# A change to a kernel

A Trainium2 kernel in raw Bass. Each change is traced through the code before it is run; then its result is given, and at the end why.

## The inputs

The reference program's inputs, by name, type and shape:

~~~text
x: float32 [3125, 128]
src: int32 [53125]
dst: int32 [53125]
edge_attr_32: float32 [53125, 32]
L0_gnn_Wq: float32 [128, 128]
L0_gnn_bq: float32 [128]
L0_gnn_Wk: float32 [128, 128]
L0_gnn_bk: float32 [128]
L0_gnn_Wv: float32 [128, 128]
L0_gnn_bv: float32 [128]
L0_gnn_We: float32 [32, 8]
L0_gnn_be: float32 [8]
L0_gnn_Wo: float32 [128, 128]
L0_gnn_bo: float32 [128]
L1_gnn_W: float32 [128, 128]
L1_gnn_b: float32 [128]
~~~

## The kernel

This version passes the check below. Parts that the changes do not touch are left out, as marked.

~~~python
from contextlib import ExitStack
import numpy as np
import concourse.bass as bass
from concourse import mybir
F32 = mybir.dt.float32
BF16 = mybir.dt.bfloat16
F16 = mybir.dt.float16
I32 = mybir.dt.int32
ALU = mybir.AluOpType
ACT = mybir.ActivationFunctionType
AX_X = mybir.AxisListType.X
P = 128
N = 3125
NT = 25
NPAD = NT * P
E = 53125
T = 13
GE = P * T
GROUPS = -(-E // GE)
H = 8
DH = 16
D = 128
EF = 32
C = H * (DH + 1)
HT = H * T
BIG = -1.0e30
EPS_LN = 1e-5
ATANH_MAX = 1.0 - 1e-5
SERIES_BELOW = 0.125
HI, LO = 50, 64
PCH = 5
XB = 8
B1_FIRST = 6
QUADS = [(4 * k, min(4 * k + 4, NT)) for k in range(-(-NT // 4))]
CH = [(0, 4), (4, 8), (8, 12), (12, 13)]
OLD_ROWS = 2
NCH = len(CH)
TA = CH[2][1]
HALF = 7
TB = CH[2][0]
LASTCUT = 3
BUSY = (3, 4, 3, 3, 3)
TV = T - 2
class Steps:
    def __init__(self, nc, eng, sem, base):
        self.nc, self.eng, self.sem, self.base, self.k = nc, eng, sem, base, 0
    def mark(self, ins):
        self.k += 1
        ins.then_inc(self.sem, 1)
    def sync(self):
        self.eng.wait_ge(self.sem, self.base + self.k)
    def then(self, ins):
        self.mark(ins)
        self.eng.wait_ge(self.sem, self.base + self.k)
    def check(self, total):
        assert self.k == total, (self.k, total)
def wait_apart(eng, sem, value, passed):
    if not isinstance(value, int):
        value = eng.to_reg(value)
    eng.wait_ge(*passed)
    eng.wait_ge(sem, value)
NA = 11
NB = 5
N1 = 17
DG = GROUPS // 2
W = 32
T1 = T + 2
T2 = 2 * T - T1
MORE = T1 - T
CH2 = [(0, 4), (4, 8), (8, T2)]
HALF2 = 6
ROW0 = [min(max(round((t + 0.5) * P * N / E - W / 2), 0), P - W) for t in range(T1)]
EB = 512 // NT
ROWS = ROW0[-1] + W
CB = -(-ROWS // EB)
BANK_ROWS = [(max(ROWS - EB * (CB - k), 0), ROWS - EB * (CB - k - 1)) for k in range(CB)]
COVER = [min(t for t in range(T1) if ROW0[t] <= e0 and ROW0[t] + W >= e1) for e0, e1 in BANK_ROWS]
TOUCH = [[t for t in range(T1) if ROW0[t] < e1 and ROW0[t] + W > e0] for e0, e1 in BANK_ROWS]
COUNT_ORDER = [sorted([(k, t) for k in range(CB) for t in TOUCH[k] if max(t, COVER[k]) == now],
                      key=lambda kt: (kt[0], kt[1] != COVER[kt[0]], kt[1])) for now in range(T1)]
LAST = [[t for now in COUNT_ORDER for k, t in now if k == bank][-1] for bank in range(CB)]
FINISHED = [k for now in COUNT_ORDER for k, t in now if t == LAST[k]]
assert FINISHED == list(range(CB))
FREED = [1 + max(k for k in range(CB) if t in TOUCH[k]) for t in range(T1)]
ROUND = 12582912.0
SOON = NT // PCH - 1
SOON_NODES = SOON * PCH * P
LATE_GROUP = GROUPS - 5
SC = H + C + 1
TILES = GROUPS * T
DQ = 104
NE = 14
NN = 2
NE1 = 1
NN1 = 13
def rsqrt(link, y, v, t):
    nc_v = link.nc.vector
    then = link.then
    then(nc_v.tensor_scalar(y.bitcast(I32), v.bitcast(I32), 1, None, ALU.logical_shift_right))
    then(nc_v.tensor_scalar(y.bitcast(I32), y.bitcast(I32), -1.0, float(0x5F3759DF), ALU.mult, ALU.add))
    for _ in range(3):
        then(nc_v.tensor_tensor(t, y, y, ALU.mult))
        then(nc_v.scalar_tensor_tensor(out=t, in0=t, scalar=-0.5, in1=v, op0=ALU.mult, op1=ALU.mult))
        then(nc_v.scalar_tensor_tensor(out=y, in0=t, scalar=1.5, in1=y, op0=ALU.add, op1=ALU.mult))
def build(nc, x, src_t, dst_t, dst_before, dst_after, dst_first, dst_run, src_run, attr, wqkv, bqkv, we, be, wo, bo, w1t, b1,
          ident_in, iota_in, imj_in, out):
    q_tab = nc.dram_tensor("q_tab", (NPAD, D), F32, kind="Internal").ap()
    kv_tab = nc.dram_tensor("kv_tab", (NPAD, 2 * D), F32, kind="Internal").ap()
    x2_tab = nc.dram_tensor("x2_tab", (NPAD, D + 1), F32, kind="Internal").ap()
    hs_tab = nc.dram_tensor("hs_tab", (NPAD, D), F32, kind="Internal").ap()
    dinv_tab = nc.dram_tensor("dinv_tab", (NPAD, 1), F32, kind="Internal").ap()
    od_tab = nc.dram_tensor("od_tab", (NPAD, 1), F32, kind="Internal").ap()
    state_tab = nc.dram_tensor("state_tab", (NPAD, SC), F32, kind="Internal").ap()
    sum_tab = nc.dram_tensor("sum_tab", (NPAD, D), F32, kind="Internal").ap()
    line_tab = nc.dram_tensor("line_tab", (2 * GROUPS, P), BF16, kind="Internal").ap()
    late_src = nc.dram_tensor("late_src", (DG, GE), I32, kind="Internal").ap()
    late_dst = nc.dram_tensor("late_dst", (DG, GE), I32, kind="Internal").ap()
    dloc_tab = nc.dram_tensor("dloc_tab", (TILES, P), BF16, kind="Internal").ap()
    with ExitStack() as ctx:
        def sb(name, shape, dt=F32):
            return ctx.enter_context(nc.sbuf_tensor(name, shape, dt))
        def pb(name, shape, dt=F32):
            return ctx.enter_context(nc.psum_tensor(name, shape, dt))
        def sem(name):
            return ctx.enter_context(nc.semaphore(name))
# ... lines 126 to 186 left out
        S = sb("S", [P, 2, T, P])
        ST = sb("ST", [P, 2, T, P])
# ... lines 189 to 204 left out
        R = sb("R", [P, 2, C + 1])
# ... lines 206 to 231 left out
        dst_more = sb("dst_more", [P, DG, MORE], I32)
        src_rest = sb("src_rest", [P, DG, T2], I32)
        dst_rest = sb("dst_rest", [P, DG, T2], I32)
        rest_nloc = sb("rest_nloc", [P, DG, T2])
        at_lane = sb("at_lane", [P, 1])
        at_edge = sb("at_edge", [P, T])
        is_more = sb("is_more", [P, T])
        more_row = sb("more_row", [P, T])
        def place(tile, at, n=DG * T1):
            return tile[:, at * DG * T1:at * DG * T1 + n]
        def runs(words):
            return words.rearrange("p (g t) -> p g t", g=DG)
# ... lines 244 to 257 left out
        def oh_key(t):
            at = t % 8 * NT * W
            return oh_keys[t // 8][:, at:at + NT * W]
# ... lines 261 to 306 left out
        s_line = sem("s_line")
        s_pool0 = sem("s_pool0")
        s_dv0 = sem("s_dv0")
        s_reset = sem("s_reset")
# ... lines 311 to 368 left out
        s_agTp = sem("s_agTp")
        s_agT = sem("s_agT")
        s_o = sem("s_o")
        s_x2 = sem("s_x2")
        s_x2st = sem("s_x2st")
        s_mean2 = sem("s_mean2")
        s_xn2 = sem("s_xn2")
        s_xn2T = sem("s_xn2T")
        s_h2T = sem("s_h2T")
        s_h1 = sem("s_h1")
        s_ss2 = sem("s_ss2")
        s_nc = sem("s_nc")
        s_ln = sem("s_ln")
        s_dinv = sem("s_dinv")
        s_b1d = sem("s_b1d")
        s_hs = sem("s_hs")
        s_hsst = sem("s_hsst")
        s_dA = sem("s_dA")
        s_dB = sem("s_dB")
        s_dM = sem("s_dM")
        s_pad = sem("s_pad")
        s_x2l = [sem(f"s_x2l{i}") for i in range(NT // PCH)]
        s_odl = sem("s_odl")
        s_dvst = sem("s_dvst")
        s_odw = sem("s_odw")
        s_faults = sem("s_faults")
        s_faultsT = sem("s_faultsT")
        s_orderly = sem("s_orderly")
        s_flat = sem("s_flat")
        s_more = sem("s_more")
        s_rest = sem("s_rest")
        s_idx1 = sem("s_idx1")
        s_shift1 = sem("s_shift1")
        s_ohr = sem("s_ohr")
        s_cnt = sem("s_cnt")
        s_cblank = sem("s_cblank")
        s_cntc = sem("s_cntc")
        s_xw1 = [sem(f"s_xw1{i}") for i in range(4)]
        s_g1 = [sem(f"s_g1{i}") for i in range(2)]
        s_S1 = sem("s_S1")
        s_agg1 = sem("s_agg1")
        s_R1 = sem("s_R1")
        s_ss1 = sem("s_ss1")
        s_zz1 = sem("s_zz1")
        s_norm1 = sem("s_norm1")
        s_th1 = sem("s_th1")
        s_y1 = sem("s_y1")
        s_yst = sem("s_yst")
        s_d1 = sem("s_d1")
        (s_e_blank, s_e_init, s_e_idx, s_e_attr, s_e_rep, s_e_repT, s_e_bias, s_e_sc, s_e_scT, s_e_z, s_e_exp, s_e_wv,
         s_e_sum, s_e_new, s_e_own) = (s_stp, s_st, s_qt, s_prod, s_bias, s_sc, s_v1, s_v1T, s_cf, s_cfT, s_v2, s_v2T,
                                       s_cb, s_cbT, s_dA)
        s_e_got = s_kv[0]
        s_e_put = s_attr
        (s_n_got, s_n_agn, s_n_agTp, s_n_agT, s_n_o, s_n_x2, s_n_put, s_n_own) = (
            s_xwin[0], s_agn, s_agTp, s_agT, s_o, s_x2, s_x2st, s_dB)
        (s_e_blank1, s_e_init1, s_e_idx1, s_e_put1, s_e_rep1, s_e_repT1, s_e_same1, s_e_sum1, s_e_new1, s_e_own1) = (
            s_dfac, s_fac, s_facd, s_z, s_p, s_wv, s_agg, s_agg1, s_rc, s_R)
        s_e_got1 = s_g1
        (s_n_got1, s_n_z1, s_n_ss1, s_n_norm1, s_n_th1, s_n_y1, s_n_put1, s_n_own1) = (
            s_xw1[0], s_zz1, s_ss1, s_norm1, s_th1, s_y1, s_yst, s_d1)
        block = ctx.enter_context(nc.Block())
        def node_rows(tab):
            return tab.rearrange("(p n) d -> p n d", n=NT)
        def node_blocks(tab):
            return tab.rearrange("(n p) d -> p n d", p=P)
        qkv_banks = [ps_q[0], ps_q[1], ps_r, ps_c]
        sums = [ps_r[:, 0:D], ps_f[:, D:2 * D]]
        count_banks = [ps_f, ps_q[0], ps_q[1], ps_s[0], ps_s[1], ps_b, ps_c]
        turned = [ps_f, ps_c]
        def h1_of(i):
            bank = [ps_q[0], ps_q[1], ps_s[0], ps_s[1], ps_b, ps_r, turned[1]][i // 4]
            return bank[:, i % 4 * D:(i % 4 + 1) * D]
        def bank_rows(k):
            w = BANK_ROWS[k][1] - BANK_ROWS[k][0]
            return count_banks[k][:, 0:NT * w].rearrange("p (h e) -> p h e", e=w)
        def row_index(c):
            w = CH[c][1] - CH[c][0]
            return ps_s[0][:, 0:w * P].rearrange("p (t e) -> p t e", e=P)
        def known(g):
            return isinstance(g, int)
        def orderly(eng, passed):
            wait_apart(eng, s_orderly, 1, passed)
            return eng.to_reg(eng.value_load(orderly_i[0:1, 0:1], min_val=0, max_val=1))
        @block.sync
        def _(sp):
# ... lines 455 to 462 left out
            for dst, src in ((first_i[:], dst_first.partition_broadcast(P)),
# ... lines 464 to 471 left out
                sp.dma_start(dst, src).then_inc(s_in, 16)
            sp.wait_ge(s_pool0, 1)
            for k in range(4):
                sp.dma_start(we4[EF * k:EF * k + EF, H * k:H * k + H], we).then_inc(s_in, 16)
            for c in range(NT // PCH):
# ... lines 477 to 481 left out
                sp.wait_ge(s_qkv, PCH * (c + 1))
                cut = rows.start + (LASTCUT if c == NT // PCH - 1 else 0)
                sp.dma_start(node_rows(kv_tab)[:, cut:rows.stop, :], qkv[:, c % 2, cut - rows.start:, D:3 * D])\
                    .then_inc(s_kvt[c % 2], 16)
# ... lines 486 to 491 left out
            def base_of(g):
                return sp.value_load(base_i[0:1, g:g + 1] if known(g) else base_i[0:1, bass.ds(g, 1)],
                                     min_val=0, max_val=N - P)
            def load_attr(g, b):
                if not (known(g) and g < 2):
                    wait_apart(sp, s_bias, g - 1, (s_base, 1))
                sp.dma_start(attr_s[:, b, 0:3, :],
                             attr[bass.ds(g, 1), 0:3 * P, :].rearrange("o (k p) e -> p (o k) e", p=P)).then_inc(s_attr[b], 16)
                sp.dma_start(attr_s[0:EF, b, 3, :],
                             attr[bass.ds(g, 1), 3 * P:T * EF, :].rearrange("o p e -> p (o e)")).then_inc(s_attr[b], 16)
            def load_queries(g, b):
                w = base_of(g)
                if not (known(g) and g < 2):
                    wait_apart(sp, s_qt, NCH * (g - 1), (s_base, 1))
                sp.dma_start(qwin[:, b, :], q_tab[bass.ds(w, P), :]).then_inc(s_qwin[b], 16)
            def load_nodes(g, b):
                w = base_of(g)
                if not (known(g) and g < 2):
                    wait_apart(sp, s_x2, 2 * g - 2, (s_base, 1))
                sp.dma_start(xwin[:, b, 0:D], x[bass.ds(w, P), :]).then_inc(s_xwin[b], 16)
            def store_nodes(g, b):
                w = base_of(g)
                wait_apart(sp, s_x2, 2 * g + 2, (s_base, 1))
                if not (known(g) and g == 0):
                    wait_apart(sp, s_x2st, 16 * g, (s_base, 1))
                sp.dma_start(x2_tab[bass.ds(w, P), :], x2[:, b, :]).then_inc(s_x2st, 16)
            def load_blocks(c):
                rows = slice(PCH * c, PCH * c + PCH)
                sp.dma_start(xt[:, rows, :], node_blocks(x2_tab)[:, rows, :]).then_inc(s_x2l[c], 16)
            def store_flat(flat, edges):
                sp.dma_start(flat.rearrange("n (p t) -> p n t", t=T), edges[:, 1::2, :]).then_inc(s_flat, 16)
            def load_rest(rest, flat):
                sp.dma_start(rest[:], flat[:, MORE * P:].rearrange("n (p t) -> p n t", t=T2)).then_inc(s_more, 16)
            def load_more(more, flat, k):
                with nc.allow_non_contiguous_dma("one edge to a partition"):
                    sp.dma_start(more[:, :, k], flat[:, P * k:P * (k + 1)].rearrange("n p -> p n")).then_inc(s_more, 16)
# ... lines 528 to 544 left out
                def turn(g, b):
                    load_attr(g, b)
                    load_queries(g, b)
                    store_nodes(g - 2, b)
                    load_nodes(g, b)
# ... lines 550 to 620 left out
            def load_window(g, i):
                w = base_of(g)
                if not (known(g) and g < 4):
                    wait_apart(sp, s_y1, g - 3, (s_base, 1))
                sp.dma_start(xwin[:, i, 0:D], x2_tab[bass.ds(w, P), 0:D]).then_inc(s_xw1[i], 16)
                sp.dma_start(xwin[:, i, D:D + 1], dinv_tab[bass.ds(w, P), :]).then_inc(s_xw1[i], 16)
            def store_out(g, b):
                w = base_of(g)
                wait_apart(sp, s_y1, g + 1, (s_base, 1))
                if not (known(g) and g == 0):
                    wait_apart(sp, s_yst, 16 * g, (s_base, 1))
                sp.dma_start(out[bass.ds(w, P), :], y_out[:, b, :]).then_inc(s_yst, 16)
# ... lines 633 to 647 left out
                def node_tile(n, rows=P):
                    sp.dma_start(e_old[:, 0:D], sum_tab[bass.ds(n * P, P), :]).then_inc(s_n_got1, 16)
                    sp.dma_start(xwin[:, 0, 0:D], x2_tab[bass.ds(n * P, P), 0:D]).then_inc(s_n_got1, 16)
                    sp.dma_start(xwin[:, 0, D:D + 1], dinv_tab[bass.ds(n * P, P), :]).then_inc(s_n_got1, 16)
                    wait_apart(sp, s_n_y1, n + 1, (s_base, 1))
                    sp.dma_start(out[bass.ds(n * P, rows), :], y_out[0:rows, 0, :]).then_inc(s_n_put1, 16)
                    wait_apart(sp, s_n_put1, 16 * n + 16, (s_base, 1))
# ... lines 655 to 658 left out
        def _(pool):
            nc.gpsimd.memset(we4[:], 0.0).then_inc(s_pool0, 1)
            pool.wait_ge(s_pool0, 1)
            def tables():
                pool.wait_ge(s_kvt[0], 16 * 4)
                pool.wait_ge(s_kvt[1], 16 * 2)
            def at(j):
                return bass.IndirectOffsetOnAxis(ap=e_idx[:, j:j + 1], axis=0)
            def keep_step(g, t):
                if t == 0:
                    wait_apart(pool, s_qt, NCH * (g - 1) + 1, (s_pool0, 1))
                if t == 4:
                    wait_apart(pool, s_qt, NCH * g, (s_pool0, 1))
                if t == 8:
                    wait_apart(pool, s_cfT, g, (s_pool0, 1))
                if t == 11:
                    wait_apart(pool, s_cbT, g, (s_pool0, 1))
            def gather(g, b):
                wait_apart(pool, s_idx, g + 1, (s_pool0, 1))
                for c, (t0, t1) in enumerate(CH):
                    if c in (0, 2) and not (known(g) and g < 2):
                        wait_apart(pool, s_wv, 2 * g - 3 + c // 2, (s_pool0, 1))
                    for t in range(t0, t1):
                        if not (known(g) and g == 0):
                            keep_step(g, t)
                        pool.indirect_dma_start(out=kv[:, b, t, :], out_offset=None, in_=kv_tab,
                                                in_offset=bass.IndirectOffsetOnAxis(ap=idx[:, b, t:t + 1], axis=0))\
                            .then_inc(s_kv[b][c], 16)
            in_order = orderly(pool, (s_pool0, 1))
            with pool.If_eq(in_order, 1):
                tables()
                gather(0, 0)
                gather(1, 1)
                with pool.Fori(1, GROUPS // 2) as n:
                    gather(2 * n, 0)
                    gather(2 * n + 1, 1)
            with pool.Else():
                tables()
                pool.wait_ge(s_tab[0], 16 * 3)
                pool.wait_ge(s_tab[1], 16 * 2)
                pool.wait_ge(s_e_init, 16 * (NT + 1))
                with pool.Fori(0, TILES) as k:
                    wait_apart(pool, s_e_idx, 2 * k + 2, (s_pool0, 1))
                    for i, (rows, tab, j) in enumerate(((e_query, q_tab, 0), (e_kv, kv_tab, 1), (e_old, state_tab, 0),
                                                        (e_od[:, 0:1], od_tab, 1))):
                        pool.indirect_dma_start(out=rows, out_offset=None, in_=tab, in_offset=at(j)).then_inc(s_e_got[i], 16)
                    wait_apart(pool, s_e_new, k + 1, (s_pool0, 1))
                    pool.indirect_dma_start(out=state_tab, out_offset=at(0), in_=e_new, in_offset=None).then_inc(s_e_put[0], 16)
                    pool.indirect_dma_start(out=od_tab, out_offset=at(1), in_=e_od[:, 1:2], in_offset=None)\
                        .then_inc(s_e_put[1], 16)
            pool.wait_ge(s_hsst, 16 * (NT // PCH))
            def gather1(n, j):
                wait_apart(pool, s_idx1, n + 1, (s_pool0, 1))
                if not (known(n) and n < 2):
                    wait_apart(pool, s_agg1, 2 * n - 2, (s_pool0, 1))
                for t in range(T2):
                    if t == HALF2:
                        wait_apart(pool, s_g1[j], 8 * T2 * (n - j) + 16 * t, (s_pool0, 1))
                    pool.indirect_dma_start(out=kv[:, j, t, 0:D], out_offset=None, in_=hs_tab,
                                            in_offset=bass.IndirectOffsetOnAxis(ap=idx[:, j, t:t + 1], axis=0))\
                        .then_inc(s_g1[j], 16)
            with pool.If_eq(in_order, 1):
                gather1(0, 0)
                gather1(1, 1)
                with pool.Fori(1, DG // 2) as m:
                    gather1(2 * m, 0)
                    gather1(2 * m + 1, 1)
            with pool.Else():
                pool.wait_ge(s_e_init1, 16 * NT)
                with pool.Fori(0, TILES) as k:
                    wait_apart(pool, s_e_idx1, 2 * k + 2, (s_pool0, 1))
                    pool.indirect_dma_start(out=e_kv[:, 0:D], out_offset=None, in_=hs_tab, in_offset=at(1)).then_inc(s_e_got1[0], 16)
                    pool.indirect_dma_start(out=e_old[:, 0:D], out_offset=None, in_=sum_tab, in_offset=at(0))\
                        .then_inc(s_e_got1[1], 16)
                    wait_apart(pool, s_e_new1, k + 1, (s_pool0, 1))
                    pool.indirect_dma_start(out=sum_tab, out_offset=at(0), in_=e_new[:, 0:D], in_offset=None)\
                        .then_inc(s_e_put1, 16)
        @block.vector
        def _(dve):
            V = nc.vector
            pre = Steps(nc, dve, s_dv0, 0)
            pre.mark(V.memset(ones_row[:], 1.0))
            for t in range(T):
                pre.mark(V.memset(row0[:, :, t:t + 1], float(ROW0[t])))
            V.memset(zero_rows[:], 0.0).then_inc(s_zero, 1)
            pre.mark(V.memset(c1[:], BIG))
            pre.mark(V.memset(c2[:], BIG))
            pre.mark(V.memset(R[:], 0.0))
            pre.mark(V.memset(wv[:], 1.0))
            def set_idx(g, b, ready):
                V.tensor_copy(idx[:, b, :], src_i[:, g, :] if known(g) else
                              src_i[:, bass.ds(g, 1), :].rearrange("p g t -> p (g t)")).then_inc(ready, 1)
            for c in range(NT // PCH):
                dve.wait_ge(s_xin[c], 16)
                for i in range(PCH * c, PCH * c + PCH):
                    pre.mark(V.bn_stats(st6[:, i, :], xt[:, i, 0:D]))
                pre.sync()
                for i in range(PCH * c, PCH * c + PCH):
                    pre.mark(V.bn_aggr(mv[:, i, :], st6[:, i, :]))
                pre.sync()
# ... lines 759 to 762 left out
            def qkv_tile(i):
                c = i // PCH
                dve.wait_ge(s_qkvp, i + 1)
                if i % PCH == 0 and c >= 2:
                    dve.wait_ge(s_tab[c % 2], 16 * (c // 2))
                    dve.wait_ge(s_kvt[c % 2], 16 * (c // 2))
                V.scalar_tensor_tensor(out=qkv[:, c % 2, i % PCH, :], in0=qkv_banks[i % 4][:, 0:3 * D], scalar=rs_a[:, i:i + 1],
                                       in1=bqkv_s[:], op0=ALU.mult, op1=ALU.add).then_inc(s_qkv, 1)
# ... lines 771 to 865 left out
            def col(tile, g):
                return tile[:, g:g + 1] if known(g) else tile[:, bass.ds(g, 1)]
            def col3(tile, g):
                return (tile[:, g:g + 1, :] if known(g) else tile[:, bass.ds(g, 1), :]).rearrange("p g t -> p (g t)")
            def shift_matrix(g, b, used, ready):
                if not (known(g) and g < 2):
                    dve.wait_ge(used, g - 1)
                V.tensor_scalar(shift[:, b, :], imj[:], col(delta, g), None, ALU.is_equal).then_inc(ready, 1)
            def edge_one_hots(g, b, ready, t0):
                V.tensor_tensor(S[:, b, t0:T, :], col3(dloc, g)[:, t0:T].unsqueeze(2).to_broadcast([P, T - t0, P]),
                                iota[:].unsqueeze(1).to_broadcast([P, T - t0, P]), ALU.is_equal).then_inc(ready, 1)
# ... lines 877 to 885 left out
            def source_one_hots(g, b, parts=(0, 1)):
                if 0 in parts and not (known(g) and g < 2):
                    dve.wait_ge(s_hist, g - 1)
                for i in parts:
                    oh, part, m = ((oh_hi, hi_f, HI), (oh_lo, lo_f, LO))[i]
                    V.tensor_tensor(oh[:, b], col3(part, g).unsqueeze(1).to_broadcast([P, m, T]),
                                    rep_hi[:, 0:m, :], ALU.is_equal).then_inc(s_oh, 1)
            def add_counts(g):
                dve.wait_ge(s_hist, g + 1)
                if not (known(g) and g == 0):
                    dve.wait_ge(s_od, g)
                V.tensor_tensor(od_s[:], od_s[:], ps_f[0:HI, 3 * D:3 * D + LO], ALU.add).then_inc(s_od, 1)
            def flat(tile):
                return tile[:].rearrange("p h t -> p (h t)")
            def reset8(tile, g):
                return (tile[:, g:g + 1] if known(g) else tile[:, bass.ds(g, 1)]).rearrange("p g h t -> p (g h t)")
            def lines(g):
                return (line[:, g:g + 1, :] if known(g) else line[:, bass.ds(g, 1), :]).rearrange("p g t -> p (g t)")
            def mask8(tile, g):
                return col3(tile, g).unsqueeze(1).to_broadcast([P, H, T])
            def scores(g, b, st, more, old):
                def product(c):
                    t0, t1 = CH[c]
                    w = t1 - t0
                    dve.wait_ge(s_kv[b][c], 16 * w * ((g - b) // 2 + 1) if known(g) else (g + (2 - b)) * (8 * w))
                    dve.wait_ge(s_qt, NCH * g + c + 1)
                    if c >= 2:
                        st.sync()
                    V.tensor_tensor(prod[:, c % 2, 0:w, :], kv[:, b, t0:t1, 0:D],
                                    ps_q[c % 2][:, 0:w * D].rearrange("p (t d) -> p t d", d=D), ALU.mult).then_inc(s_prod, 1)
                def per_head(c):
                    t0, t1 = CH[c]
                    dve.wait_ge(s_prod, NCH * g + c + 1)
                    st.mark(V.tensor_reduce(sc[:, :, t0:t1].rearrange("p h t -> p t h"),
                                            prod[:, c % 2, 0:t1 - t0, :].rearrange("p t (h d) -> p t h d", d=DH),
                                            AX_X, ALU.add))
# ... lines 922 to 941 left out
            def scan_partitions(g, b, st):
                dve.wait_ge(s_v1T, g + 1)
                if not (known(g) and g < 2):
                    dve.wait_ge(s_cfT, g - 1)
                st.mark(V.tensor_copy(c1[:, b, 0:1], c1[:, 1 - b, P:P + 1]))
                V.tensor_tensor_scan(out=c1[:, b, 1:P + 1], data0=lines(g), data1=p_v1, initial=c1[:, 1 - b, P:P + 1],
                                     op0=ALU.add, op1=ALU.max).then_inc(s_cf, 1)
            def backward(g, b, st):
                if known(g) and g == 0:
                    dve.wait_ge(s_reset8, 2 * H)
                dve.wait_ge(s_cfT, g + 1)
                st.then(V.tensor_tensor(tmp8[:], mask8(fwd_mask, g), p_c1.unsqueeze(2).to_broadcast([P, H, T]), ALU.add))
                st.then(V.tensor_tensor(f2[:], f1[:], tmp8[:], ALU.max))
                V.tensor_tensor_scan(out=flat(bx)[:, ::-1], data0=reset8(bwd_reset8, g), data1=flat(f2)[:, ::-1],
                                     initial=BIG, op0=ALU.add, op1=ALU.max).then_inc(s_v2, 1)
            def first_row(g, st):
                if not (known(g) and g == 0):
                    dve.wait_ge(s_rc, g)
                st.mark(V.tensor_scalar(isf[:], iota[0:H, :], col(ofirst[0:H], g), None, ALU.is_equal))
            def scan_partitions_back(g, b, st):
                dve.wait_ge(s_v2T, g + 1)
                V.tensor_tensor_scan(out=c2[:, 0:P][:, ::-1], data0=lines(g + GROUPS), data1=p_v2[:, ::-1],
                                     initial=BIG, op0=ALU.add, op1=ALU.max).then_inc(s_cb, 1)
                dve.wait_ge(s_cb, g + 1)
                st.then(V.tensor_tensor(dfac[:], c1[:, b, 0:1], c2[:, 0:1], ALU.subtract))
                V.tensor_scalar(dfac[:], dfac[:], 0.0, None, ALU.min).then_inc(s_dfac, 1)
            def shifted(g, b, st):
                dve.wait_ge(s_cbT, g + 1)
                st.then(V.tensor_tensor(tmp8[:], mask8(bwd_mask, g), p_c2.unsqueeze(2).to_broadcast([P, H, T]), ALU.add))
                st.then(V.tensor_tensor(tmp8[:], bx[:], tmp8[:], ALU.max))
                V.tensor_tensor(z[:], sc[:], tmp8[:], ALU.subtract).then_inc(s_z, 1)
            def factor(g):
                dve.wait_ge(s_fac, g + 1)
                V.scalar_tensor_tensor(out=facd[:], in0=ident[0:H, 0:H], scalar=fac[:], in1=ident[0:H, 0:H],
                                       op0=ALU.mult, op1=ALU.subtract).then_inc(s_facd, 1)
            def weigh(g, b):
                dve.wait_ge(s_p, g + 1)
                w4 = wv[:, :, 0:C].rearrange("p t (h e) -> p t h e", e=DH + 1)
                for t0, t1 in ((0, TB), (TB, T)):
                    V.tensor_tensor(w4[:, t0:t1, :, 0:DH], kv[:, b, t0:t1, D:2 * D].rearrange("p t (h d) -> p t h d", d=DH),
                                    w4[:, t0:t1, :, DH:DH + 1].to_broadcast([P, t1 - t0, H, DH]), ALU.mult).then_inc(s_wv, 1)
            def carry(g, b, st):
                dve.wait_ge(s_rc, g + 1)
                st.mark(V.tensor_scalar(fb[:], p_fb, 1.0, None, ALU.add))
                st.mark(V.tensor_copy(R[:, b, C:C + 1], p_rc[:, C:C + 1]))
                st.sync()
                st.mark(V.tensor_tensor(R[:, b, 0:C].rearrange("p (h e) -> p h e", h=H),
                                        p_rc[:, 0:C].rearrange("p (h e) -> p h e", h=H),
                                        fb[:].unsqueeze(2).to_broadcast([P, H, DH + 1]), ALU.mult))
            def add_sums(g, b, st):
                st.sync()
                V.tensor_tensor(R[:, b, :], R[:, b, :], ps_r[:, 0:C + 1], ALU.add).then_inc(s_R, 1)
            def average(g, b, st):
                dve.wait_ge(s_R, g + 1)
                r3 = R[:, b, 0:C].rearrange("p (h e) -> p h e", h=H)
                st.then(V.tensor_scalar(rden[:].unsqueeze(2), r3[:, :, DH:DH + 1], 1e-10, None, ALU.add))
                st.then(V.reciprocal(rden[:], rden[:]))
                V.tensor_tensor(agn[:].rearrange("p (h d) -> p h d", h=H), r3[:, :, 0:DH],
                                rden[:].unsqueeze(2).to_broadcast([P, H, DH]), ALU.mult).then_inc(s_agn, 1)
            def new_rows(g, b):
                dve.wait_ge(s_o, g + 1)
                dve.wait_ge(s_xwin[b], 16 * ((g - b) // 2 + 1) if known(g) else (g + (2 - b)) * 8)
                if not (known(g) and g < 2):
                    dve.wait_ge(s_x2st, 16 * (g - 1))
                V.tensor_tensor(x2[:, b, 0:D], ps_f[:, D:2 * D], xwin[:, b, 0:D], ALU.add).then_inc(s_x2, 1)
                V.tensor_copy(x2[:, b, D:D + 1], R[:, b, C:C + 1]).then_inc(s_x2, 1)
            def square_norm(i):
                dve.wait_ge(s_xn2, i + 1)
                if i >= 2:
                    dve.wait_ge(s_ss2, i - 1)
                V.scalar_tensor_tensor(out=hsq[:, i % 2, :], in0=xn[:, i % XB, :], scalar=1.0, in1=xn[:, i % XB, :],
                                       op0=ALU.mult, op1=ALU.mult, accum_out=ss_t[:, i:i + 1]).then_inc(s_ss2, 1)
            def settle(g, b, old):
                if old:
                    new_rows(g - 2, b)
                if not (known(g) and g == 0):
                    add_counts(g - 1)
            def step(g, b, edges=True, nodes=True, more=True, far=True, old=True):
                A = Steps(nc, dve, s_dA, NA * g)
                B = Steps(nc, dve, s_dB, NB * (g - 1))
                if edges:
                    scores(g, b, A, more, old)
                else:
                    settle(g, b, old)
                if edges:
# ... lines 1027 to 1051 left out
            def tile_ids(k, st, idx_ready, rep_ready):
                V.tensor_copy(e_idx[:, 0:1], dst_i[:].rearrange("p g t -> p (g t)")[:, bass.ds(k, 1)]).then_inc(idx_ready, 1)
                V.tensor_copy(e_idx[:, 1:2], src_i[:].rearrange("p g t -> p (g t)")[:, bass.ds(k, 1)]).then_inc(idx_ready, 1)
                dve.wait_ge(idx_ready, 2 * k + 2)
                st.then(V.tensor_copy(e_ids[:], e_idx[:]))
                V.tensor_scalar(dst_rep, iota[:], 0.0, e_ids[:, 0:1], ALU.mult, ALU.add).then_inc(rep_ready, 1)
                V.tensor_scalar(src_rep, iota[:], 0.0, e_ids[:, 1:2], ALU.mult, ALU.add).then_inc(rep_ready, 1)
# ... lines 1059 to 1108 left out
            def edge_tile1(k):
                st = Steps(nc, dve, s_e_own1, NE1 * k)
                tile_ids(k, st, s_e_idx1, s_e_rep1)
                dve.wait_ge(s_e_repT1, k + 1)
                V.tensor_scalar(same_dst, ps_s[0][:, 0:P], e_ids[:, 0:1], None, ALU.is_equal).then_inc(s_e_same1, 1)
                for s_got in s_e_got1:
                    dve.wait_ge(s_got, 16 * k + 16)
                dve.wait_ge(s_e_sum1, k + 1)
                V.tensor_tensor(e_new[:, 0:D], e_old[:, 0:D], ps_r[:, 0:D], ALU.add).then_inc(s_e_new1, 1)
                dve.wait_ge(s_e_put1, 16 * k + 16)
# ... lines 1119 to 1132 left out
            def late_rows():
                st = Steps(nc, dve, s_rest, 0)
                dve.wait_ge(s_more, 32 + 32 * MORE)
                st.mark(V.tensor_tensor(rest_nloc[:], base_f[:, 1::2].unsqueeze(2).to_broadcast([P, DG, T2]), dst_rest[:],
                                        ALU.subtract))
                st.then(V.tensor_tensor(run_row[:, :, T:], dst_more[:], base_f[:, ::2].unsqueeze(2).to_broadcast([P, DG, MORE]),
                                        ALU.subtract))
                for k in range(T, T1):
                    st.mark(V.tensor_scalar(run_row[:, :, k:k + 1], run_row[:, :, k:k + 1], float(ROW0[k]), None, ALU.subtract))
                st.sync()
            def set_rest(n, j):
                V.tensor_copy(idx[:, j, 0:T2], src_rest[:, n, :] if known(n) else
                              src_rest[:, bass.ds(n, 1), :].rearrange("p g t -> p (g t)")).then_inc(s_idx1, 1)
            def source_places(M_):
                M_.mark(V.tensor_scalar(src_key[:, :, 0:T], src_run_i[:], -(P - 1) / 2, 1.0 / P, ALU.add, ALU.mult))
                M_.then(V.tensor_scalar(src_key[:, :, T:], src_more[:], -(P - 1) / 2, 1.0 / P, ALU.add, ALU.mult))
                M_.then(V.tensor_scalar(src_key, src_key, ROUND, None, ALU.add))
                M_.then(V.tensor_scalar(src_key, src_key, ROUND, None, ALU.subtract))
                M_.mark(V.scalar_tensor_tensor(out=src_lane[:, :, 0:T], in0=src_key[:, :, 0:T], scalar=-float(P), in1=src_run_i[:],
                                               op0=ALU.mult, op1=ALU.add))
                M_.then(V.scalar_tensor_tensor(out=src_lane[:, :, T:], in0=src_key[:, :, T:], scalar=-float(P), in1=src_more[:],
                                               op0=ALU.mult, op1=ALU.add))
                M_.then(V.scalar_tensor_tensor(out=src_key, in0=src_key, scalar=float(W), in1=run_row[:],
                                               op0=ALU.mult, op1=ALU.add))
            def row_stats(M_, c):
                tiles = range(PCH * c, PCH * c + PCH)
                dve.wait_ge(s_x2l[c], 16)
                for i in tiles:
                    M_.mark(V.bn_stats(st6[:, i, :], xt[:, i, 0:D]))
                M_.sync()
                for i in tiles:
                    M_.mark(V.bn_aggr(mv[:, i, :], st6[:, i, :]))
                M_.sync()
                V.tensor_scalar(neg_mean[:, PCH * c:PCH * c + PCH], mv[:, PCH * c:PCH * c + PCH, 0], -1.0, None, ALU.mult)\
                    .then_inc(s_mean2, 1)
            in_order = orderly(dve, (s_tab[0], 16))
            with dve.If_eq(in_order, 1):
                M_ = Steps(nc, dve, s_dM, 0)
# ... lines 1171 to 1186 left out
            with dve.Else():
# ... lines 1188 to 1200 left out
                M_ = Steps(nc, dve, s_dM, 0)
# ... lines 1202 to 1240 left out
            dve.wait_ge(s_h1, NT)
            for i in range(NT):
                dve.wait_ge(s_b1d, i + 1)
                V.scalar_tensor_tensor(out=hs_t[:, i, :], in0=h1_of(i), scalar=a_[:, i:i + 1], in1=b1d[:, i, :],
                                       op0=ALU.mult, op1=ALU.add).then_inc(s_hs, 1)
            V.memset(R[:, 1, :], 0.0).then_inc(s_R1, 1)
            for k in range(0, NT * W, P):
                w = min(P, NT * W - k)
                M_.mark(V.tensor_scalar(iota_key[:, k:k + w], iota[:, 0:w], float(k), None, ALU.add))
            M_.sync()
            dve.wait_ge(s_hs, NT)
            def shift1(g, b):
                if not (known(g) and g < 2):
                    dve.wait_ge(s_agg1, g - 1)
                V.tensor_scalar(shift[:, b, :], imj[:], col(delta, g), None, ALU.is_equal).then_inc(s_shift1, 1)
            def run_one_hots(n, t):
                if not (known(n) and n == 0):
                    dve.wait_ge(s_cnt, CB * (n - 1) + FREED[t])
                V.tensor_scalar(oh_key(t), iota_key, run_col(src_key, n, t), None, ALU.is_equal).then_inc(s_ohr, 1)
                V.tensor_scalar(oh_node[:, t, :], iota_b[:], run_col(src_lane, n, t), None, ALU.is_equal).then_inc(s_ohr, 1)
            def run_col(tile, n, t):
                flat_ = tile.rearrange("p g t -> p (g t)")
                return flat_[:, n * T1 + t:n * T1 + t + 1] if known(n) else flat_[:, bass.ds(n * T1 + t, 1)]
            def window(g, b, i, st, more):
                dve.wait_ge(s_agg1, g + 1)
                V.tensor_copy(R[:, b, 0:D], sums[b]).then_inc(s_R1, 1)
                dve.wait_ge(s_R1, g + 2)
                dve.wait_ge(s_xw1[i], 32 * ((g - i) // 4 + 1) if known(g) else (g + (4 - i)) * 8)
                st.then(V.tensor_scalar(zz[:, b, :], R[:, b, 0:D], xwin[:, i, D:D + 1], None, ALU.mult))
                if more:
                    shift1(g + 2, b)
                st.mark(V.scalar_tensor_tensor(out=hsq[:, b, :], in0=zz[:, b, :], scalar=1.0, in1=zz[:, b, :], op0=ALU.mult,
                                               op1=ALU.mult, accum_out=ss2[:, b:b + 1]))
            def pair(n, j, more=True, far=True):
                st = Steps(nc, dve, s_d1, N1 * n)
                window(2 * n, 0, 2 * j, st, more)
                if far:
                    for t in range(T1):
                        run_one_hots(n + 2, t)
                    dve.wait_ge(s_g1[j], 8 * T2 * (n + 2 - j))
                    set_rest(n + 2, j)
                window(2 * n + 1, 1, 2 * j + 1, st, more)
                v_, y_, t_, a_ = [sm2[:, i, :] for i in range(4)]
                st.sync()
                st.then(V.tensor_scalar(v_, ss2[:], 1e-30, None, ALU.max))
                rsqrt(st, y_, v_, t_)
                V.tensor_tensor(nrm2[:], ss2[:], y_, ALU.mult).then_inc(s_norm1, 1)
                dve.wait_ge(s_th1, n + 1)
                st.then(V.scalar_tensor_tensor(out=a_, in0=y_, scalar=1e15, in1=th2[:], op0=ALU.min, op1=ALU.mult))
                for b in range(2):
                    g = 2 * n + b
                    if not (known(g) and g < 2):
                        dve.wait_ge(s_yst, 16 * (g - 1))
                    V.scalar_tensor_tensor(out=y_out[:, b, :], in0=zz[:, b, :], scalar=a_[:, b:b + 1],
                                           in1=xwin[:, 2 * j + b, 0:D], op0=ALU.mult, op1=ALU.add).then_inc(s_y1, 1)
                st.check(N1)
            with dve.If_eq(in_order, 1):
                for n in range(2):
                    for t in range(T1):
                        run_one_hots(n, t)
                shift1(0, 0)
                shift1(1, 1)
                pair(0, 0)
                pair(1, 1)
                with dve.Fori(1, DG // 2 - 1) as m:
                    pair(2 * m, 0)
                    pair(2 * m + 1, 1)
                pair(DG - 2, 0, far=False)
                pair(DG - 1, 1, more=False, far=False)
            with dve.Else():
                V.memset(e_new, 0.0).then_inc(s_e_blank1, 1)
                dve.wait_ge(s_e_init1, 16 * NT)
                with dve.Fori(0, TILES) as k:
                    edge_tile1(k)
                with dve.Fori(0, NT) as n:
                    node_tile1(n)
        @block.scalar
        def _(act):
            A = nc.scalar
            def centred(i):
                if i % PCH == 0:
                    act.wait_ge(s_mean, i // PCH + 1)
                if i >= 4:
                    act.wait_ge(s_xnT, i - 3)
                A.activation(xn[:, i % 4, :], xt[:, i, 0:D], ACT.Relu, bias=neg_mean[:, i:i + 1]).then_inc(s_xn, 1)
# ... lines 1326 to 1345 left out
            def one_hots(g, b, chunks):
                if 0 in chunks and not (known(g) and g < 2):
                    act.wait_ge(s_agg, g - 1)
                for c in chunks:
                    t0, t1 = CH[c]
                    for t in range(t0, t1):
                        A.activation(S[:, b, t, :], iota[:], ACT.Abs, bias=nloc[:, g, t:t + 1] if known(g) else
                                     nloc[:, bass.ds(g, 1), t:t + 1].rearrange("p g t -> p (g t)")).then_inc(s_Sab, 1)
                    act.wait_ge(s_Sab, TA * g + t1)
                    A.activation(S[:, b, t0:t1, :], S[:, b, t0:t1, :], ACT.Relu, bias=1.0, scale=-1.0).then_inc(s_Sa, 1)
            def pick_group(g, b):
                A.copy(pick[:, b, :], (ident[0:GROUPS, g:g + 1] if known(g) else ident[0:GROUPS, bass.ds(g, 1)])
                       .to_broadcast([GROUPS, P])).then_inc(s_pick, 1)
            def row_one_hots(g, b, chunks):
                if 0 in chunks and not (known(g) and g < 2):
                    act.wait_ge(s_qt, NCH * (g - 1))
                for c in chunks:
                    t0, t1 = CH[c]
                    act.wait_ge(s_dr, NCH * g + c + 1)
                    A.activation(ST[:, b, t0:t1, :], row_index(c), ACT.Abs, bias=imj[:, 0:1], scale=-1.0).then_inc(s_sta, 1)
                    act.wait_ge(s_sta, NCH * g + c + 1)
                    A.activation(ST[:, b, t0:t1, :], ST[:, b, t0:t1, :], ACT.Relu, bias=1.0, scale=-1.0).then_inc(s_st, 1)
            def agg_copy(g):
                act.wait_ge(s_agTp, g + 1)
                if not (known(g) and g == 0):
                    act.wait_ge(s_o, g)
                A.copy(agT[:], ps_f[:, 0:D]).then_inc(s_agT, 1)
            def carry_factor(g):
                act.wait_ge(s_dfac, g + 1)
                A.activation(fac[:], dfac[:], ACT.Exp).then_inc(s_fac, 1)
            def weights(g):
                act.wait_ge(s_z, g + 1)
                if not (known(g) and g == 0):
                    act.wait_ge(s_agg, g)
                A.activation(wv[:, :, 0:C].rearrange("p t (h e) -> p h t e", e=DH + 1)[:, :, :, DH], z[:], ACT.Exp)\
                    .then_inc(s_p, 1)
            def step(g, b, nodes=True, more=True, far=True, rows=(0, 1, 2, 3)):
                if more:
                    row_one_hots(g + 1, 1 - b, rows)
                    if far:
                        pick_group(g + 2, b)
                    one_hots(g + 1, 1 - b, (0, 1))
                carry_factor(g)
                weights(g)
                if nodes:
                    agg_copy(g - 1)
                if more:
                    one_hots(g + 1, 1 - b, (2,))
            def forward_copies():
                for h in range(H):
                    A.copy(fwd_reset8[:, :, h, :], fwd_reset[:]).then_inc(s_reset8, 1)
            def backward_copies():
                for h in range(H):
                    A.copy(bwd_reset8[:, :, h, :], bwd_reset[:, :, ::-1]).then_inc(s_reset8, 1)
# ... lines 1400 to 1429 left out
            def centred2(i):
                if i % PCH == 0:
                    act.wait_ge(s_mean2, i // PCH + 1)
                if i >= XB:
                    act.wait_ge(s_xn2T, i - XB + 1)
                    act.wait_ge(s_ss2, i - XB + 1)
                A.activation(xn[:, i % XB, :], xt[:, i, 0:D], ACT.Relu, bias=neg_mean[:, i:i + 1]).then_inc(s_xn2, 1)
# ... lines 1437 to 1455 left out
            def norm_part(n):
                act.wait_ge(s_norm1, n + 1)
                A.activation(th2[:], nrm2[:], ACT.Tanh).then_inc(s_th1, 1)
            def one_hots1(n, j, chunks=CH2):
                if chunks[0][0] == 0 and not (known(n) and n < 2):
                    act.wait_ge(s_agg1, 2 * n - 2)
                for t0, t1 in chunks:
                    for t in range(t0, t1):
                        A.activation(S[:, j, t, :], iota[:], ACT.Abs, bias=rest_nloc[:, n, t:t + 1] if known(n) else
                                     rest_nloc[:, bass.ds(n, 1), t:t + 1].rearrange("p g t -> p (g t)")).then_inc(s_Sab, 1)
                    act.wait_ge(s_Sab, TA * GROUPS + T2 * n + t1)
                    A.activation(S[:, j, t0:t1, :], S[:, j, t0:t1, :], ACT.Relu, bias=1.0, scale=-1.0).then_inc(s_S1, 1)
            def count_copies(n, banks):
                if 0 in banks and not (known(n) and n == 0):
                    act.wait_ge(s_agg1, 2 * n - 1)
                for k in banks:
                    act.wait_ge(s_cnt, CB * n + k + 1)
                    A.copy(counts[:, :, BANK_ROWS[k][0]:BANK_ROWS[k][1]], bank_rows(k)).then_inc(s_cntc, 1)
# ... lines 1474 to 1477 left out
                def pair(n, j, more=True, far=True):
                    if more:
                        count_copies(n + 1, range(CB))
                    if far:
                        one_hots1(n + 2, j, CH2[:2])
                    norm_part(n)
                    if far:
                        one_hots1(n + 2, j, CH2[2:])
# ... lines 1486 to 1499 left out
        def _(pe):
            M = nc.tensor
            pe.wait_ge(s_id, 16)
            def turn_tile(i):
                pe.wait_ge(s_xn, i + 1)
                if i >= 2:
                    pe.wait_ge(s_hT, i - 1)
                M.transpose(ps_s[i % 2][:, 0:D], xn[:, i % 4, :], ident[:]).then_inc(s_xnT, 1)
# ... lines 1508 to 1530 left out
            def bias(g, b, parts):
                if 0 in parts:
                    if not (known(g) and g == 0):
                        pe.wait_ge(s_sc, g)
                    M.matmul(p_bias, ones_row[:], be_r[:].rearrange("p t h -> p (t h)"), start=True, stop=False)
                    pe.wait_ge(s_attr[b], 32 * ((g - b) // 2 + 1) if known(g) else (g + (2 - b)) * 16)
                for k in parts:
                    r, w = (P, 4 * H) if k < 3 else (EF, H)
                    mm = M.matmul(p_bias[:, 4 * H * k:4 * H * k + w], attr_s[0:r, b, k, :], we4[0:r, 0:w],
                                  start=False, stop=k == 3)
                if 3 in parts:
                    mm.then_inc(s_bias, 1)
            def stay_busy(n):
                for _ in range(n):
                    M.matmul(ps_s[1][:], iota_b[:], busy_cols, start=True, stop=True)
            def spread_rows(g, b, chunks):
                for c in chunks:
                    t0, t1 = CH[c]
                    if not (known(g) and g == 0 and c == 0):
                        pe.wait_ge(s_sta, NCH * g + c)
                    if c == 0:
                        pe.wait_ge(s_pick, g + 1)
                    M.matmul(row_index(c), pick[:, b, :], dloc_g[:, t0:t1, :], start=True, stop=True)\
                        .then_inc(s_dr, 1)
            def query(g, b, chunks):
                if 0 in chunks:
                    pe.wait_ge(s_qwin[b], 16 * ((g - b) // 2 + 1) if known(g) else (g + (2 - b)) * 8)
                for c in chunks:
                    t0, t1 = CH[c]
# ... lines 1560 to 1566 left out
            def turned_front(g):
                pe.wait_ge(s_v1, g + 1)
                M.transpose(p_v1, f1[:, :, T - 1], ident[:]).then_inc(s_v1T, 1)
# ... lines 1570 to 1685 left out
            def turn_nodes(k):
                if k >= 2:
                    pe.wait_ge(s_h2T, k - 1)
                for i in range(*QUADS[k]):
                    pe.wait_ge(s_xn2, i + 1)
                    M.transpose(turned[k % 2][:, i % 4 * D:(i % 4 + 1) * D], xn[:, i % XB, :], ident[:]).then_inc(s_xn2T, 1)
            turn_nodes(0)
            for k, quad in enumerate(QUADS):
                if k + 1 < len(QUADS):
                    turn_nodes(k + 1)
                pe.wait_ge(s_h2T, k + 1)
                for i in range(*quad):
                    M.matmul(h1_of(i), hT[:, k % 2, i % 4 * D:(i % 4 + 1) * D], w1_s[:], start=True, stop=True).then_inc(s_h1, 1)
            pe.wait_ge(s_dinv, 1)
            M.transpose(ps_f[0:NT, 0:P], dinv_t[:], ident[:]).then_inc(s_dinvT, 1)
            pe.wait_ge(s_dvrow, 1)
            def count(n):
                if not (known(n) and n == 0):
                    pe.wait_ge(s_cntc, CB * n)
                for t in range(T1):
                    if t % 4 == 0:
                        pe.wait_ge(s_ohr, 2 * T1 * n + 2 * min(t + 4, T1))
                    for k, tile in COUNT_ORDER[t]:
                        keys = oh_key(tile).rearrange("p (h w) -> p h w", w=W)
                        r0, r1 = BANK_ROWS[k]
                        e0, e1 = max(ROW0[tile], r0), min(ROW0[tile] + W, r1)
                        mm = M.matmul(bank_rows(k)[:, :, e0 - r0:e1 - r0], oh_node[:, tile, :],
                                      keys[:, :, e0 - ROW0[tile]:e1 - ROW0[tile]], start=tile == COVER[k], stop=tile == LAST[k])
                        if tile == LAST[k]:
                            mm.then_inc(s_cnt, 1)
            def carried(g, b):
                pe.wait_ge(s_shift1, g + 1)
                pe.wait_ge(s_R1, g + 1)
                M.matmul(sums[b], shift[:, b, :], R[:, 1 - b, 0:D], start=False, stop=True).then_inc(s_agg1, 1)
            def counted_sums(n):
                if known(n) and n == 0:
                    pe.wait_ge(s_cblank, 1)
                pe.wait_ge(s_cntc, CB * (n + 1))
                for i in range(NT):
                    M.matmul(sums[0], counts[:, i, :], hs_t[:, i, :], start=(i == 0), stop=False)
                carried(2 * n, 0)
            def gathered_sums(n, j, more):
                if more:
                    pe.wait_ge(s_cntc, CB * (n + 1) + 1)
                pe.wait_ge(s_S1, len(CH2) * (n + 1))
                pe.wait_ge(s_g1[j], 8 * T2 * (n + 2 - j))
                for t in range(T2):
                    M.matmul(sums[1], S[:, j, t, :], kv[:, j, t, 0:D], start=(t == 0), stop=False)
                carried(2 * n + 1, 1)
            def pair(n, j, more=True):
                counted_sums(n)
                if more:
                    count(n + 1)
                gathered_sums(n, j, more)
            with pe.If_eq(in_order, 1):
                pe.wait_ge(s_hs, NT)
                count(0)
                pair(0, 0)
                pair(1, 1)
                with pe.Fori(1, DG // 2 - 1) as m:
                    pair(2 * m, 0)
                    pair(2 * m + 1, 1)
                pair(DG - 2, 0)
                pair(DG - 1, 1, more=False)
            with pe.Else():
                with pe.Fori(0, TILES) as k:
                    wait_apart(pe, s_e_rep1, 2 * k + 2, past)
                    M.transpose(ps_s[0][:, 0:P], dst_rep, ident[:]).then_inc(s_e_repT1, 1)
                    wait_apart(pe, s_e_same1, k + 1, past)
                    wait_apart(pe, s_e_got1[0], 16 * k + 16, past)
                    M.matmul(ps_r[:, 0:D], same_dst, e_kv[:, 0:D], start=True, stop=True).then_inc(s_e_sum1, 1)
def kernel(**inputs):
    import concourse.bacc as _bacc
    from concourse.bass_utils import run_bass_kernel_spmd as _run
    a = {k: np.ascontiguousarray(v) for k, v in inputs.items()}
    def filled(v, rows, value=0):
        full = np.full((rows,) + v.shape[1:], value, v.dtype)
        full[:len(v)] = v
        return full
    def lanes(v):
        return v.reshape(GROUPS, P, T).transpose(1, 0, 2)
    def in_runs(v):
        return v.reshape(DG, 2, T, P)[:, 0]
    src = filled(a["src"], GROUPS * GE, N)
    dst = filled(a["dst"], GROUPS * GE, N)
    runs = dst.reshape(GROUPS * P, T)
    before = np.concatenate([np.full(1, -1, np.int32), runs[:-1, T - 1]]).reshape(GROUPS, P).T
    after = np.concatenate([runs[1:, 0], np.full(1, -1, np.int32)]).reshape(GROUPS, P).T
# ... lines 1774 to 1793 left out
    aps = {k: nc.dram_tensor(f"in_{k}", v.shape, mybir.dt.from_np(v.dtype), kind="ExternalInput").ap()
           for k, v in ins.items()}
    out = nc.dram_tensor("out", (N, D), F32, kind="ExternalOutput").ap()
# ... lines 1797 to 1800 left out
~~~

## The check

Each version is built for the chip and then run in the instruction-level simulator with its race detector on. The run must end, and the outputs must be finite and agree with the reference within bounds. A version can fail by a data race, a semaphore race, a deadlock, NaN or inf, wrong values, a read of memory that it has not written, or a refusal by the build. The simulator fills memory that was never written with NaN and refuses most reads of bytes that still belong to an earlier tile.

## Change 1, to the kernel above

~~~diff
--- before.py
+++ after.py
@@ -713,7 +713,7 @@
                     wait_apart(pool, s_agg1, 2 * n - 2, (s_pool0, 1))
                 for t in range(T2):
                     if t == HALF2:
-                        wait_apart(pool, s_g1[j], 8 * T2 * (n - j) + 16 * t, (s_pool0, 1))
+                        wait_apart(pool, s_g1[j], 8 * T2 * (n - j) + 16 * (t - 1), (s_pool0, 1))
                     pool.indirect_dma_start(out=kv[:, j, t, 0:D], out_offset=None, in_=hs_tab,
                                             in_offset=bass.IndirectOffsetOnAxis(ap=idx[:, j, t:t + 1], axis=0))\
                         .then_inc(s_g1[j], 16)
~~~

### Trace

1. The diff has one hunk, in `gather1` on the GpSimd queue. At `t == HALF2` the threshold of `wait_apart` on `s_g1[j]` goes from `8 * T2 * (n - j) + 16 * t` to `8 * T2 * (n - j) + 16 * (t - 1)`. It touches semaphores `s_g1[0]` and `s_g1[1]`, and indirectly the gathers into `kv[:, j, t, 0:D]`. No buffer, bank or shape changes.

2. Constants: T = 13, T1 = T + 2 = 15, T2 = 26 − 15 = 11, HALF2 = 6. E/GE = 53125/1664 rounds up to 32 groups, so DG = 16. Each gather runs 11 DMAs, each with `.then_inc(s_g1[j], 16)`, so one gather adds 176. The base 8·11·(n−j) is 88·(n−j): n = 0 or 1 gives 0; n = 2, j = 0 gives 176; n = 3, j = 1 gives 176; n = 8, j = 0 gives 704; n = 15, j = 1 gives 1232. The base is the exact total of all earlier gathers on that semaphore.

3. Is the new operand legal? `t` is a Python 6, so the offset is 80. For known n the value is an int and goes through `eng.to_reg`; inside `pool.Fori` it is the same kind of register expression with another constant. The build has nothing new to object to here.

4. Can the wait block for ever? At t = 6, six DMAs of this gather are issued, so the semaphore is going to base + 96. A threshold of base + 80 is below that: 80 for n = 0, 256 for n = 2, 1312 for n = 15. It is always reached, so no deadlock arises.

5. Is data exposed? The slots `kv[:, j, t, 0:D]` are distinct per t. Reuse is held by `wait_apart(pool, s_agg1, 2 * n - 2, ...)`; for n = 2 it needs 2, met after `carried(1, 1)`, which follows the matmuls of pair 0 that read slot 0. The consumer waits in `gathered_sums` with `pe.wait_ge(s_g1[j], 8 * T2 * (n + 2 - j))`: n = 0 gives 176, n = 1 gives 176, n = 15 gives 1408. Those are full totals, so the matmuls read landed rows. `idx[:, j, :]` is rewritten by `set_rest` only after the same full total. No data race or wrong value follows from the hunk.

6. Is the earlier trip's remainder able to mix in? Before gather n + 2 on the same j, `set_rest(n + 2, j)` follows `dve.wait_ge(s_g1[j], 8 * T2 * (n + 2 - j))`, and pool then waits on `s_idx1`. So at entry the semaphore stands exactly at the base, with no outstanding increment. Only the six DMAs of the current gather matter.

7. Which increments meet base + 80? DMAs t = 0..5 are all in flight on one semaphore, with no wait between them. The old threshold, base + 96, needed all six, so it had one possible meaning. The new one is five sixteens out of six. DMAs 0..4 can supply it, or 1..5, or a mixture of engine completions, since each DMA's increment comes as separate engine writes. The Trainium skill's DMA page states that nothing orders DMAs across the 16 engines, and that with two DMAs in flight on one semaphore a lower multiple of 16 can be filled by the later one. Placing them all on the GpSimd queue therefore does not fix which five finish.

8. Does another line order them? `store_nodes` holds each next increment behind `wait_apart(sp, s_x2st, 16 * g, ...)`, and `gather` gives each chunk its own `s_kv[b][c]`, whose consumer waits for the chunk's full count. `gather1` has no such line between t = 0 and t = 5. The wait itself can be met by different increments; that no data depends on its partial meaning does not remove this. It occurs in `gather1(0, 0)` at the first trip, value 80, and in every later call.

9. The path lies under `pool.If_eq(in_order, 1)`. Where `orderly_i` is set is left out; if the input took the other arm, the changed line would not run.

10. Weighing: memory accesses remain ordered by full-count waits and nothing hangs. The sole fault is the ambiguous threshold on `s_g1[j]`, met first at n = 0, t = 6, on every ordered run. The forecast is a semaphore race there, with the remaining doubt in whether the detector treats gathers of one queue as completing in order.

Verdict before the run: it fails with a semaphore race (chance of passing: 10 in 100).

### Result

The version failed with a semaphore race.

~~~text
SemaphoreRace: Pool (I-1915) waits for semaphore $233 s_g10 >= 80, which can be met by Pool (I-1896) (incremented it to 16), Pool (I-1899) (incremented it to 32), Pool (I-1902) (incremented it to 48), Pool (I-1905) (incremented it to 64), Pool (I-1908) (incremented it to 80) and also by Pool (I-1899) (incremented it to 32), Pool (I-1902) (incremented it to 48), Pool (I-1905) (incremented it to 64), Pool (I-1908) (incremented it to 80), Pool (I-1911) (incremented it to 96): on hardware the wait may pass after either.
~~~

## Trying a fix

Step 7 found this fault: `s_g10 >= 80` on Pool is met by the first five increments, I-1896 to I-1908, or by I-1899 to I-1911. The wait for 80 must precede issue of gather 5, so that only gathers 0 to 4 can supply it.

~~~diff
--- before.py
+++ after.py
@@ -713,6 +713,6 @@
                     wait_apart(pool, s_agg1, 2 * n - 2, (s_pool0, 1))
                 for t in range(T2):
-                    if t == HALF2:
-                        wait_apart(pool, s_g1[j], 8 * T2 * (n - j) + 16 * (t - 1), (s_pool0, 1))
+                    if t == HALF2 - 1:
+                        wait_apart(pool, s_g1[j], 8 * T2 * (n - j) + 16 * t, (s_pool0, 1))
                     pool.indirect_dma_start(out=kv[:, j, t, 0:D], out_offset=None, in_=hs_tab,
                                             in_offset=bass.IndirectOffsetOnAxis(ap=idx[:, j, t:t + 1], axis=0))\
~~~

At `t = 5` the threshold is still base + 80, and exactly five gathers have been issued, so all five are needed. Gather 5 is issued after the wait and may still be in flight when gather 6 is issued, as the change intended. Full totals stay 176 per gather and no wait becomes unreachable. Six gathers instead of five may follow the wait, a small risk for descriptor space, but `gather(0, 0)` already issues thirteen without waiting on their completion. Chance of passing: 95 in 100.

The patched version passed the check.

The run confirms, in the simulator and not on a chip, that the wait at `t == HALF2 - 1` has one meaning and hides no second fault. For the check the patch cures the fault: exactly gathers 0 to 4 can supply the threshold, and gather 5 may still be in flight at gather 6. It gives up the overlap of gather 5 with the five before it. No other printed place needs mending.

## Why change 1 failed

The message names two sets of increments that can each meet the wait for 80. The rule behind it is in the Trainium skill's DMA page: DMAs on one queue may finish out of order, so a partial count does not say which have landed. The increment of gather 5, which the lowered threshold does not count, is issued before the wait and is ordered neither after the wait nor after the five increments that it counts. Before the change, the threshold was the total of everything issued on `s_g1[j]`, so only one set of increments could meet it. The data was and is guarded by full-total waits before `set_rest` and in `gathered_sums`.

On a chip. Only the checker objects to this; by the code and the pages no harm to the result on a chip follows (not run).

The trace in hindsight. The forecast of a semaphore race was right, and step 7 decided it. Step 3 has a false detail: `wait_apart` calls `eng.to_reg` only when the value is not an int, so for known n the int goes straight to `eng.wait_ge`, and only the expression inside `pool.Fori` goes through `eng.to_reg`; its conclusion, that the build accepts the line, stands. The result settles the doubt in step 10, whether gathers of one queue count as finishing in order: for the count of this wait on their shared semaphore the checker does not treat them so. It also settles step 9: the ordered arm was run, though the lines that set `orderly_i` are left out. The patched version passed with the same full totals, which agrees with step 5: the consumers' waits needed no change.

To carry over. When a threshold on a semaphore shared by several DMAs in flight is lowered, check that every increment it does not count is ordered after the wait, or after the increments that it counts; otherwise move the wait to before the DMAs that are not awaited are issued, or give those DMAs their own semaphore and update every consumer's wait.
